# A change to a kernel

A Trainium2 kernel in Tile for eight cores. Each change is traced through the code before it is run; then its result is given, and at the end why.

## The inputs

From the reference program:

~~~python
kernel_name = 'mk_sandwich_d2_jaxref_r8_82e15a'
~~~

The reference program's inputs, by name, type and shape, before any split over the cores:

~~~text
L0_attn_x: bfloat16 [4, 1024, 128]
L0_attn_Wq: bfloat16 [128, 128]
L0_attn_Wk: bfloat16 [128, 128]
L0_attn_Wv: bfloat16 [128, 128]
L0_attn_Wo: bfloat16 [128, 128]
L0_ffn_centroids: bfloat16 [8, 128]
L0_ffn_ln_g: bfloat16 [8, 128]
L0_ffn_ln_b: bfloat16 [8, 128]
L0_ffn_w1: bfloat16 [8, 512, 128]
L0_ffn_b1: bfloat16 [8, 512]
L0_ffn_w2: bfloat16 [8, 128, 512]
L0_ffn_b2: bfloat16 [8, 128]
L1_attn_W_qkv: bfloat16 [128, 384]
L1_attn_b_qkv: bfloat16 [384]
L1_attn_W_proj: bfloat16 [128, 128]
L1_attn_b_proj: bfloat16 [128]
L1_ffn_ln_scale: bfloat16 [128]
L1_ffn_ln_bias: bfloat16 [128]
L1_ffn_attn_w: bfloat16 [128, 128]
L1_ffn_attn_b: bfloat16 [128]
L1_ffn_gate_w: bfloat16 [8, 128]
L1_ffn_w1: bfloat16 [8, 128, 512]
L1_ffn_b1: bfloat16 [8, 512]
L1_ffn_w2: bfloat16 [8, 512, 128]
L1_ffn_b2: bfloat16 [8, 128]
L1_ffn_next_w: bfloat16 [128, 128]
L1_ffn_next_b: bfloat16 [128]
~~~

## The kernel

This version passes the check below. Parts that the changes do not touch are left out, as marked.

~~~python
import numpy as np
from concourse import mybir
import concourse.bass as bass
from concourse.replica_groups import get_hbm_peer
A = mybir.ActivationFunctionType
OP = mybir.AluOpType
F16 = mybir.dt.float16
F32 = mybir.dt.float32
BF = mybir.dt.bfloat16
EPS = 1e-5
SC = 8 ** -0.5
T_A = float(np.log(0.85 / 0.15))
T_B = float(np.log(0.95 / 0.05))
T_C = float(np.log(0.25 / 0.75))
T_D = float(np.log(0.1 / 0.9))
def input_shard_spec():
    return {
        "L0_attn_x": (("core_a", "core_b"), None, None),
        "L1_ffn_w1": ("core_b", None, None),
        "L1_ffn_b1": ("core_b", None),
        "L1_ffn_w2": ("core_b", None, None),
        "L1_ffn_b2": ("core_b", None),
    }
def _tables():
# ... lines 25 to 28 left out
    cs = np.stack([np.tile(np.cos(e).T, (16, 1)), np.tile(np.sin(e).T, (16, 1))], 1)
# ... lines 30 to 48 left out
def kernel(tc, ins, outs):
    nc = tc.nc
    out = outs[0]
    cs_np, b16_np, delta_np, rowm_np = _tables()
    cs_d = nc.inline_tensor(cs_np, name="cs_tab")
    b16_d = nc.inline_tensor(b16_np, name="b16_tab")
    dl_d = nc.inline_tensor(delta_np, name="dl_tab")
    rm_d = nc.inline_tensor(rowm_np, name="rm_tab")
    with tc.sbuf_pool(name="cst", bufs=1) as cp, tc.sbuf_pool(name="wk", bufs=3) as wp, \
         tc.psum_pool(name="ps", bufs=1) as pp:
        body(tc, nc, ins, out, cs_d, b16_d, dl_d, rm_d, cp, wp, pp)
def body(tc, nc, ins, out, cs_d, b16_d, dl_d, rm_d, cp, wp, pp):
    V, S, G, T = nc.vector, nc.scalar, nc.gpsimd, nc.tensor
    x_d = ins["L0_attn_x"][0]
    def ct(shape, dt, name):
        return cp.tile(shape, dt, name=name)
    def pst(shape, dt=F32, tag="m", bufs=3):
        return pp.tile(shape, dt, name="ps_" + tag, tag=tag, bufs=bufs)
    def wt(shape, dt, name, bufs=3):
        return wp.tile(shape, dt, name=name, tag=name, bufs=bufs)
# ... lines 69 to 90 left out
    def row(r, ap):
        n = ap.shape[0]
        nc.sync.dma_start(rows[r:r + n, :], ap)
# ... lines 94 to 132 left out
    ET = mybir.EngineType
    with tc.manual_schedule(engines={ET.PE, ET.Activation, ET.DVE, ET.Pool}):
        compute(**{k: v for k, v in locals().items() if k not in ("k",)})
class Clock:
    def __init__(self):
        self.free, self.cur = {}, None
    def add(self, e, dur):
        s = self.cur
        st = self.free.get(e, 0.0)
        if s is not None:
            st = max(st, s.end + (0.06 if s.eng == e else 0.17))
        self.free[e] = st + dur
        if s is not None:
            s.end, s.eng = st + dur, e
def _n(ap):
    n = 1
    for d in ap.shape[1:]:
        n *= d
    return n
class Timed:
    def __init__(self, eng, name, clock):
        self.eng, self.name, self.clock = eng, name, clock
    def __getattr__(self, op):
        f = getattr(self.eng, op)
        if not callable(f) or op == "partition_id":
            return f
        def call(*a, **k):
            out = a[0] if a else k.get("out")
            if out is not None and hasattr(out, "shape"):
                n = _n(out)
                if self.name == "D":
                    if op in ("bn_stats", "reduce_max", "tensor_reduce"):
                        n = _n(a[1])
                    half = op == "tensor_scalar" and out.dtype == F16 and a[1].dtype == F16
                    d = 0.08 + n * (0.00026 if half else 0.00104) + (0.06 if op == "scalar_tensor_tensor" else 0.0)
                elif self.name == "A":
                    d = 0.16 + n * 0.00072
                else:
                    d = 0.345 + 0.16 * n if OP.pow in list(a) + list(k.values()) else 0.14 + n * 0.0034
                self.clock.add(self.name, d)
            return f(*a, **k)
        return call
class CountPE:
    def __init__(self, eng, clock):
        self.eng, self.cols, self.us, self.clock = eng, 0.0, 0.0, clock
    def matmul(self, out, lhsT, rhs, **kw):
        n = 1
        for d in out.shape[1:]:
            n *= d
        self.cols += n * lhsT.shape[0] / 128
        self.clock.add("P", max(n * 0.000513, 0.027) + (0.1 if lhsT.shape[0] < 128 else 0.0))
        self.us += max(n / 1950 * (0.5 if lhsT.shape[0] == 32 else 1.0), 0.027)
        return self.eng.matmul(out, lhsT=lhsT, rhs=rhs, **kw)
    def transpose(self, out, in_, ident):
        self.cols += out.shape[1] * in_.shape[0] / 128
        self.clock.add("P", out.shape[1] * 0.000513)
        self.us += out.shape[1] / 1950
        return self.eng.transpose(out, in_, ident)
def compute(tc, nc, out, cp, wp, pp, V, S, G, T, ct, pst, wt, x_sb, wn, b16, ident, identb, cs, par, rows, w1T, w2T, b1n, b2p,
            brow, b1L1, delta4, wqkv, wproj, awT, w1b, w2b, rowm, pid, **_):
    clock = Clock()
    T = CountPE(T, clock)
    V, S, G = Timed(V, "D", clock), Timed(S, "A", clock), Timed(G, "G", clock)
# ... lines 196 to 220 left out
    def stats(mv, src):
        st = wt([128, 6], F32, "bnst", 6)
        V.bn_stats(st[:], src)
        V.bn_aggr(mv, st[:])
# ... lines 225 to 228 left out
    live, slive, freed, sfreed = [0], [0], [], []
    def after(times, n):
        for _ in range(n):
            if times:
                at = times.pop(0)
                if clock.cur is not None:
                    clock.cur.end = max(clock.cur.end, at)
    def room(n=1):
        while live[0] + n > 3:
            yield 0.05
        live[0] += n
        after(freed, n)
    def sroom():
        while slive[0] >= 2:
            yield 0.05
        slive[0] += 1
        after(sfreed, 1)
    def free(n=1):
        live[0] -= n
        if clock.cur is not None:
            freed.extend([clock.cur.end] * n)
    def sfree():
        slive[0] -= 1
        if clock.cur is not None:
            sfreed.append(clock.cur.end)
    def prep_stats(ks):
        for k in ks:
            stats(mv[:, k], x_sb[:, k // 2, k % 2])
        n = len(ks)
        ve = wt([128, 8], F32, "ve")
        V.tensor_scalar(ve[:, 0:n], mv[:, ks[0]:ks[0] + n, 1], EPS, None, OP.add)
        G.tensor_tensor(rs[:, ks[0]:ks[0] + n], ve[:, 0:n], pw[:, 0:n], OP.pow)
    def prep(g):
        first = g <= 1
        C = S.copy if first else V.tensor_copy
# ... lines 264 to 285 left out
        yield 0.6
        t3 = wt([128, 2, 128], F16, "t3")
        csv = cs[:, g].rearrange("p i (k q) -> p i q k", q=2)[:, :, bass.ds(par, 1), :].rearrange("p i o k -> p i (o k)")
        V.tensor_tensor(t3[:], qv[:, 0:2], csv, OP.mult)
        yield from room()
        kp = pst([128, 2, 256])
        T.matmul(kp[:, 0], lhsT=wqk[:, 0, 0:128], rhs=xnT[:, gs], start=True, stop=True)
        T.matmul(kp[:, 1], lhsT=wqk[:, 0, 128:256], rhs=xnT[:, gs], start=True, stop=True)
        C(va[:, 2 * g:2 * g + 2, :, 0:8], qv[:, 2:4].rearrange("p k (h d) -> p k h d", d=8))
        free()
        yield 0.7
        E = V if first else G
        t2 = wt([128, 2, 256], F16, "t2")
        qr = wt([128, 128], F16, "qr")
        V.tensor_tensor(t2[:], kp[:], cs[:, g], OP.mult)
        free()
        E.tensor_tensor(qr[:], t3[:, 0], t3[:, 1], OP.add)
        for j in range(4):
            js = slice(32 * j, 32 * j + 32)
            (V if first or j < 2 else G).tensor_tensor(kz[js, j, gs], t2[js, 0], t2[js, 1], OP.add)
        yield 0.8
        if first:
            for c in range(4):
                if c < 2:
                    V.tensor_scalar(qc[:, g, c], qr[:], mk[:, c:c + 1], None, OP.mult)
                else:
                    S.activation(qc[:, g, c], qr[:], A.Copy, scale=mk[:, c:c + 1])
        else:
            G.tensor_tensor(qc[:, g], qr[:].unsqueeze(1).to_broadcast([128, 4, 128]), mk[:].unsqueeze(2).to_broadcast([128, 4, 128]), OP.mult)
        yield 1.5
    x1 = ct([128, 4, 128], F32, "x1")
    otile = {}
    last_pv = {}
    def units(g):
        kbs = [2 * g, 2 * g + 1] + list(range(2 * g))
        return [(g, kb, hf, i == len(kbs) - 1 and hf == 1, i == 0 and hf == 0) for i, kb in enumerate(kbs) for hf in range(2)]
    obank = [None, 144]
    def new_o(g):
        obank[0] = pst([128, 512], tag="o", bufs=1)
        T.matmul(obank[0][:], lhsT=zer[:, 0:128], rhs=zer[:], start=True, stop=False, skip_group_check=True)
        otile[g] = obank[0][:, 0:144].rearrange("p (h d) -> p h d", d=9)
    def fill(n):
        n = int(n)
        while n > 64:
            c = obank[1]
            m = min(n, 512 - c)
            T.matmul(obank[0][:, c:c + m], lhsT=zer[:, 0:128], rhs=zer[:, 0:m], start=False, stop=False, skip_group_check=True)
            n -= m
    def scores(u):
        g, kb, hf = u[:3]
        n = 64 if kb == 2 * g + 1 else 128
        st = pst([128, 2, 512], tag="st", bufs=2)
        diag = kb >= 2 * g
        for jj in range(2):
            j = 2 * hf + jj
            T.matmul(st[:, jj, 0:4 * n], lhsT=kz[:, j, 128 * kb:128 * kb + 128],
                     rhs=qc[:, g, :, 128 - n:128], start=True, stop=not diag)
        if diag:
            for jj in range(2):
                T.matmul(st[:, jj, 0:4 * n].rearrange("p (c q) -> p c q", c=4)[:, :, 0:64], lhsT=identb,
                         rhs=cmn[:].unsqueeze(1).to_broadcast([128, 4, 64]), start=False, stop=True)
        return st
    def expo(u, st):
        g, kb, hf = u[:3]
        n = 64 if kb == 2 * g + 1 else 128
        pt = wt([128, 2, 512], BF, "pt", 4)
        S.activation(pt[:, :, 0:4 * n], st[:, :, 0:4 * n], A.Exp, scale=SC)
        return pt
    def pvmm(u, pt):
        g, kb, hf, last = u[:4]
        n = 64 if kb == 2 * g + 1 else 128
        if g not in otile:
            new_o(g)
        o = otile[g]
        for c in range(4):
            for jj in range(2):
                h = 4 * (2 * hf + jj) + c
                T.matmul(o[128 - n:128, h, :], lhsT=pt[:, jj, n * c:n * c + n], rhs=va[:, kb, h, :],
                         start=False, stop=(last and c == 3 and jj == 1), skip_group_check=True)
    def rstd(src, tagm, n=1):
        m = wt([128, 2], F32, tagm + "m")
        stats(m[:], src)
        e = wt([128, 2], F32, tagm + "e")
        V.tensor_scalar(e[:, 0:1], m[:, 1:2], EPS, None, OP.add)
        G.tensor_tensor(e[:, 1:2], e[:, 0:1], pw[:, 0:1], OP.pow)
        return m, e
    cT = ct([128, 128], F32, "cT")
    cT16 = ct([128, 16], F16, "cT16")
    w1g = ct([128, 8, 512], F16, "w1g")
    def prep2():
        yield from room()
        tp = pst([128, 128], BF)
        T.transpose(tp[:], rows[:], identb)
        yield 0.5
        V.tensor_copy(cT[:], tp[:])
        V.tensor_copy(cT16[:, 0:8], cT[:, 0:8])
        free()
        V.tensor_copy(lnbM[:, 0:136:17], cT[:, 16:24])
        yield 0.8
        for e in range(8):
            V.tensor_scalar(w1g[:, e], w1T[:, e], cT[:, 8 + e:9 + e], None, OP.mult)
            yield 0.5
        yield from room()
        bp = pst([16, 512])
        for e in range(8):
            T.matmul(bp[:], lhsT=lnbM[:, 16 * e:16 * e + 16], rhs=w1T[:, e], start=(e == 0), stop=(e == 7))
            if e % 2:
                yield 0.6
        yield 1.2
        V.tensor_tensor(b1p[0:8].rearrange("p t f -> p (t f)"), bp[0:8], b1n[:], OP.add)
        free()
        yield 0.5
    ctot = ct([128, 4], F32, "ctot")
    zc = ct([128, 1], F32, "zc")
    G.memset(zc[:], 0.0)
    def shift(m, r, old, g, n):
        c = wt([128, 2], F32, "shc")
        G.tensor_tensor(c[:, 0:n], m, r, OP.mult)
        G.tensor_tensor(ctot[:, g:g + n], old, c[:, 0:n], OP.subtract)
    x2 = ct([128, 4, 128], F32, "x2")
    x3T = ct([128, 513], F16, "x3T")
    past = set()
    rcs = ct([128, 4, 16], F32, "rcs")
    def stage2(g, slow=None):
        tail = g == 3 and slow is None
        xout, tout, side = slow or (x2[:, g], x3T[:, 128 * g:128 * g + 128], par)
        C = S.copy if tail else V.tensor_copy
        o = otile[g]
        rc = rcs[:, g]
        V.reciprocal(rc, o[:, :, 8])
        on = wt([128, 16, 8], F16, "on")
        V.tensor_tensor(on[:], o[:, :, 0:8], rc.unsqueeze(2).to_broadcast([128, 16, 8]), OP.mult)
        yield 0.7
        yield from room()
        tp = pst([128, 128], F16)
        T.transpose(tp[:], on[:].rearrange("p h d -> p (h d)"), ident[:])
        yield 0.35
        oT = wt([128, 128], F16, "oT")
        C(oT[:], tp[:])
        free()
        yield 0.4
        yield from room()
        ao = pst([128, 128])
        T.matmul(ao[:], lhsT=oT[:], rhs=wvo[:, 1], start=True, stop=True)
        yield 0.35
        m, e = rstd(ao[:], "l1")
        yield 1.5
        V.scalar_tensor_tensor(x1[:, g], ao[:], e[:, 1:2], x_sb[:, g, bass.ds(side, 1)].rearrange("p o d -> p (o d)"), OP.mult, OP.add)
        free()
        shift(m[:, 0:1], e[:, 1:2], zc[:], g, 1)
        yield 0.65
        m = wt([128, 2], F32, "l2m")
        stats(m[:], x1[:, g])
        e2 = wt([128, 3], F32, "l2e")
        V.tensor_scalar(e2[:, 0:1], m[:, 1:2], EPS, None, OP.add)
        V.tensor_scalar(e2[:, 1:3], m[:, 1:2].to_broadcast([128, 2]), 1.0 + EPS, EPS * EPS, OP.mult, OP.add)
        r = wt([128, 3], F32, "l2r")
        G.tensor_tensor(r[:], e2[:], pw[:, 8:11], OP.pow)
        yield 1.8
        z = wt([128, 128], F16, "z")
        V.tensor_scalar(z[:], x1[:, g], m[:, 0:1], r[:, 1:2], OP.subtract, OP.mult)
        rho = wt([128, 1], F32, "rho")
        V.tensor_tensor(rho[:], r[:, 0:1], r[:, 2:3], OP.mult)
        yield 0.45
        yield from room()
        tp = pst([128, 128], F16)
        T.transpose(tp[:], z[:], ident[:])
        yield 0.35
        zT = wt([128, 128], F16, "zT")
        C(zT[:], tp[:])
        free()
        xs = wt([128, 128], F16, "xs")
        G.tensor_scalar(xs[:], z[:], rho[:, 0:1], None, OP.mult)
        yield 0.4
        yield from room()
        while not weights.done:
            yield 0.05
        af = pst([128, 8])
        T.matmul(af[:], lhsT=zT[:], rhs=cT16[:, 0:8], start=True, stop=True)
        yield 0.3
        mx = wt([128, 4], F32, "mx")
        V.reduce_max(mx[:, 0:1], af[:], axis=mybir.AxisListType.X)
        w16 = w16s[g % 2]
        V.tensor_scalar(w16[:, 0:8], af[:], mx[:, 0:1], None, OP.is_equal)
        free()
        V.tensor_tensor(mx[:, 1:2], mx[:, 0:1], rho[:, 0:1], OP.mult)
        yield 0.5
        while slow is None and g >= 1 and g - 1 not in past:
            yield 0.05
        zTe = wt([128, 8, 128], F16, "zTe", 2)
        yield from room()
        M = pst([128, 4, 128])
        for e in range(4):
            T.matmul(M[:, e], lhsT=w16[:, e:e + 1].to_broadcast([128, 128]), rhs=ident[:], start=True, stop=True)
        S.activation(mx[:, 2:3], mx[:, 1:2], A.Exp, scale=-1.0)
        yield 0.5
        V.tensor_tensor(zTe[:, 0:4], M[:], zT[:].unsqueeze(1).to_broadcast([128, 4, 128]), OP.mult)
        free()
        yield from room()
        M = pst([128, 4, 128])
        for e in range(4):
            T.matmul(M[:, e], lhsT=w16[:, 4 + e:5 + e].to_broadcast([128, 128]), rhs=ident[:], start=True, stop=True)
        yield 0.6
        V.tensor_tensor(zTe[:, 4:8], M[:], zT[:].unsqueeze(1).to_broadcast([128, 4, 128]), OP.mult)
        free()
        V.tensor_scalar(mx[:, 3:4], mx[:, 2:3], 1.0, None, OP.add)
        V.reciprocal(mx[:, 2:3], mx[:, 3:4])
        V.tensor_scalar(w16[:, 8:16], w16[:, 0:8], mx[:, 2:3], None, OP.mult)
        w32 = wt([128, 8], F32, "w32")
        V.tensor_scalar(w32[:], w16[:, 0:8], mx[:, 2:3], None, OP.mult)
        yield 0.9
        yield from room()
        h = pst([128, 4, 128])
        hs = [wt([128, 2, 128], F16, "hs", 4) for _ in range(2)]
        ohT = wt([128, 128], F16, "ohT")
        for t in range(4):
            for e in range(8):
                T.matmul(h[:, t], lhsT=w1g[:, e, 128 * t:128 * t + 128], rhs=zTe[:, e], start=(e == 0 and t == 0), stop=False, skip_group_check=True)
            if t == 0:
                yield from room()
                tp2 = pst([128, 128], F16)
                T.transpose(tp2[:], w16[:], ident[:])
                C(ohT[:], tp2[:])
                free()
            if t < 3 and not tail:
                yield 0.5
            if t == 3:
                for t_ in range(4):
                    T.matmul(h[:, t_], lhsT=b1p[:, t_], rhs=ohT[:], start=False, stop=(t_ == 3), skip_group_check=True)
        yield 0.4
        if tail:
            V.tensor_scalar(hs[0][:], h[:, 0:2], 0.0, None, OP.max)
            S.activation(hs[1][:], h[:, 2:4], A.Relu)
        else:
            for i in range(2):
                V.tensor_scalar(hs[i][:], h[:, 2 * i:2 * i + 2], 0.0, None, OP.max)
        free()
        past.add(g)
        yield 0.8
        if g >= 2 and slow is None:
            ys = []
            for i in range(2):
                yield from room()
                y = pst([128, 4, 128])
                for t in range(4):
                    T.matmul(y[:].rearrange("p e d -> p (e d)"), lhsT=hs[t // 2][:, t % 2], rhs=w2T[:, t, 4 * i:4 * i + 4].rearrange("p e d -> p (e d)"), start=(t == 0), stop=(t == 3))
                yield 0.9
                ya, yb = [wt([128, 2, 128], F16, n, 4) for n in ("ysa", "ysb")]
                for e in range(2):
                    S.activation(ya[:, e], y[:, e], A.Copy, scale=w32[:, 4 * i + e:4 * i + e + 1])
                if tail:
                    V.tensor_tensor(yb[:], y[:, 2:4], w32[:, 4 * i + 2:4 * i + 4].unsqueeze(2).to_broadcast([128, 2, 128]), OP.mult)
                else:
                    for e in range(2):
                        S.activation(yb[:, e], y[:, 2 + e], A.Copy, scale=w32[:, 4 * i + 2 + e:4 * i + e + 3])
                ys += [ya[:, 0], ya[:, 1], yb[:, 0], yb[:, 1]]
                free()
            yield 0.6
            yield from room()
            os_ = pst([128, 128])
            T.matmul(os_[:], lhsT=ident[:], rhs=xs[:], start=True, stop=False)
            T.matmul(os_[:], lhsT=ohT[:], rhs=b2p[:], start=False, stop=False)
            for e in range(8):
                T.matmul(os_[:], lhsT=ident[:], rhs=ys[e], start=False, stop=(e == 7))
            yield 0.6
            held = True
        else:
            yield from room()
            os_ = pst([128, 128])
            T.matmul(os_[:], lhsT=ohT[:], rhs=b2p[:], start=True, stop=True)
            yield 0.4
            acc = wt([128, 128], F32, "yacc")
            V.tensor_tensor(acc[:], os_[:], xs[:], OP.add)
            free()
            for i in range(2):
                yield from room()
                y = pst([128, 4, 128])
                for t in range(4):
                    T.matmul(y[:].rearrange("p e d -> p (e d)"), lhsT=hs[t // 2][:, t % 2], rhs=w2T[:, t, 4 * i:4 * i + 4].rearrange("p e d -> p (e d)"), start=(t == 0), stop=(t == 3))
                yield 1.1
                for e in range(4):
                    na = wt([128, 128], F32, "yacc")
                    V.scalar_tensor_tensor(na[:], y[:, e], w32[:, 4 * i + e:4 * i + e + 1], acc[:], OP.mult, OP.add)
                    acc = na
                    if e == 1:
                        yield 0.7
                free()
            yield 0.8
            os_ = acc
            held = False
        m, e = rstd(os_[:], "l3")
        yield 1.5
        V.scalar_tensor_tensor(xout, os_[:], e[:, 1:2], x1[:, g], OP.mult, OP.add)
        if held:
            free()
        shift(m[:, 0:1], e[:, 1:2], ctot[:, g:g + 1], g, 1)
        yield 0.65
        m, e = rstd(xout, "l4")
        yield 1.5
        xn3 = wt([128, 128], F16, "xn3")
        V.tensor_scalar(xn3[:], xout, m[:, 0:1], e[:, 1:2], OP.subtract, OP.mult)
        yield 0.4
        yield from room()
        tp = pst([128, 128], F16)
        T.transpose(tp[:], xn3[:], ident[:])
        yield 0.35
        C(tout, tp[:])
        free()
        yield 0.4
    x3oA = ct([128, 256], F16, "x3oA")
    x3oM = ct([128, 128], F16, "x3oM")
    x3oB = ct([128, 129], F16, "x3oB")
    sending = [False]
    def exchange(cols, dst, stream):
        while sending[0]:
            yield 0.05
        sending[0] = True
        with tc.collective(replica_groups=[list(range(8))], shared_outs=[dst[:]], sems=1, stream=stream) as cc:
            for arm in tc.SwitchCoreId([mybir.EngineType.Pool], n=128):
                peer = get_hbm_peer(arm.pa)
                cc.remote_dma(dst[:], x3T[:, cols], remote_sem=cc.sems[0], pid=peer.peer_pid,
                              routing_id=peer.peer_routing_id, dma_engine_mask=peer.peer_dma_mask)
            yield -2.2
            cc.wait_inc(cc.sems[0], 16, acquire=[dst[:]])
        sending[0] = False
        yield 0.2
    wvp = ct([128, 128], F16, "wvp")
    prb = ct([128, 128], F32, "prb")
    awg = ct([128, 128], F16, "awg")
    ab = ct([128, 1], F32, "ab")
    nrow = ct([1, 4, 128], F16, "nrow")
    def consts():
        wvT = ct([128, 128], BF, "wvT")
        yield from room()
        tpv = pst([128, 128], BF)
        T.transpose(tpv[:], wqkv[:, 256:384], identb)
        yield 0.8
        V.tensor_copy(wvT[:], tpv[:])
        free()
        b16T = ct([128, 6], BF, "b16T")
        V.tensor_copy(b16T[:, 0:1], cT[:, 58:59])
        V.tensor_copy(b16T[:, 1:2], cT[:, 60:61])
        V.tensor_copy(b16T[:, 2:6], cT[:, 62:66])
        V.tensor_scalar(awg[:], awT[:, 0], cT[:, 59:60], None, OP.mult)
        yield 0.8
        yield from room()
        pv = pst([128, 128])
        T.matmul(pv[:], lhsT=wvT[:], rhs=wproj[:], start=True, stop=True)
        yield 0.8
        V.tensor_copy(wvp[:], pv[:])
        free()
        yield from room()
        pb = pst([1, 128])
        T.matmul(pb[:], lhsT=b16T[:, 0:1], rhs=wproj[:], start=True, stop=True)
        yield 0.8
        prow = ct([1, 128], F16, "prow")
        V.tensor_tensor(prow[:], pb[:], brow[:, 128:256], OP.add)
        free()
        yield 0.8
        yield from room()
        pb2 = pst([128, 128])
        T.matmul(pb2[:], lhsT=ones[0:1, :], rhs=prow[:], start=True, stop=True)
        yield 0.8
        V.tensor_copy(prb[:], pb2[:])
        free()
        yield from room()
        ap_ = pst([128, 1])
        T.matmul(ap_[:], lhsT=awT[:, 0], rhs=b16T[:, 1:2], start=True, stop=True)
        yield 0.8
        V.tensor_tensor(ab[:], ap_[:], cT[:, 61:62], OP.add)
        free()
        yield from room()
        nb = pst([1, 4, 128])
        for g in range(4):
            T.matmul(nb[:, g], lhsT=b16T[:, 2 + g:3 + g], rhs=awT[:, 1], start=True, stop=True)
        yield 0.8
        V.tensor_tensor(nrow[:], nb[:], brow[:, 0:128].unsqueeze(1).to_broadcast([1, 4, 128]), OP.add)
        free()
        yield 0.8
    q3 = ct([128, 512], F16, "q3")
    k3 = ct([128, 8, 128], F16, "k3")
    pj = []
    npv = [0, 0]
    def pj_init(hf):
        if hf == 0:
            obank[0] = bk = pst([128, 512], tag="o", bufs=1)
            obank[1] = 258
            T.matmul(bk[:], lhsT=zer[:, 0:128], rhs=zer[:], start=True, stop=False, skip_group_check=True)
        else:
            yield from room()
            bk = pst([128, 512])
            T.matmul(bk[:, 0:258], lhsT=zer[:, 0:128], rhs=zer[:, 0:258], start=True, stop=False, skip_group_check=True)
        pj.append(bk[:, 0:258].rearrange("p (g d) -> p g d", g=2))
        yield 0.3
    def s3q(c0, n, dve=False):
        yield from room()
        qp = pst([128, 512])
        T.matmul(qp[:, 0:n], lhsT=wqkv[:, 0:128], rhs=x3T[:, c0:c0 + n], start=True, stop=True)
        yield 0.3
        if dve:
            V.tensor_scalar(q3[:, c0:c0 + n], qp[:, 0:n], cT[:, 56:57], None, OP.add)
        else:
            S.activation(q3[:, c0:c0 + n], qp[:, 0:n], A.Identity, bias=cT[:, 56:57])
        free()
        yield 0.1
    def s3kv(src, b0, n, dve=False):
        yield from room()
        kp = pst([128, 512])
        T.matmul(kp[:, 0:n], lhsT=wqkv[:, 128:256], rhs=src, start=True, stop=True)
        yield 0.3
        kd = k3[:, b0:b0 + n // 128].rearrange("p b k -> p (b k)")
        if dve:
            V.tensor_scalar(kd, kp[:, 0:n], cT[:, 57:58], None, OP.add)
        else:
            S.activation(kd, kp[:, 0:n], A.Identity, bias=cT[:, 57:58])
        free()
        yield from room()
        vp = pst([128, 4, 128])
        for k in range(n // 128):
            T.matmul(vp[:, k], lhsT=src[:, 128 * k:128 * k + 128], rhs=wvp[:], start=True, stop=True)
        yield 0.4
        V.tensor_tensor(v3[:, b0:b0 + n // 128, 0:128], vp[:, 0:n // 128], prb[:].unsqueeze(1).to_broadcast([128, n // 128, 128]), OP.add)
        free()
        yield 0.1
    def unit(nb_, w, segs):
# ... lines 711 to 716 left out
        W = nb_ * w
        def tl(name, dt=F16):
            t = wt([128, 1024], dt, name, 4)
            return t[:, 0:W], (t[:, 0:W] if nb_ == 1 else t[:, 0:W].rearrange("p (a b) -> p a b", a=nb_))
# ... lines 721 to 752 left out
    def in_range(dst, r, lim):
        n = r.shape[1]
        a = wt([128, 64], F32, "rga")
        V.tensor_scalar(a[:, 0:n], r, 1.0 / lim, None, OP.is_ge)
        b = wt([128, 64], F32, "rgb")
        V.scalar_tensor_tensor(b[:, 0:n], r, lim, a[:, 0:n], OP.is_le, OP.mult)
        V.tensor_reduce(dst, b[:, 0:n], axis=mybir.AxisListType.X, op=OP.min)
# ... lines 760 to 778 left out
    def lnstat2(src):
        m = wt([128, 2, 2], F32, "s4m", 8)
        for i in range(2):
            stats(m[:, i], src[:, i, 0:128])
        return m
# ... lines 784 to 866 left out
        m = lnstat2(gl)
        e = wt([128, 4], F32, "s4f")
        V.tensor_scalar(e[:, 0:2], m[:, :, 1], EPS, None, OP.add)
        G.tensor_tensor(e[:, 2:4], e[:, 0:2], pw[:, 0:2], OP.pow)
        yield 1.6
        gc = wt([128, 2, 128], F16, "gc4")
        for i in range(2):
            V.tensor_scalar(gc[:, i], gl[:, i], m[:, i, 0:1], None, OP.subtract)
        dst = wt([128, 2, 128], BF, "late") if slow else fins[hf]
        for i in range(2):
            V.scalar_tensor_tensor(dst[:, i], gc[:, i], e[:, 2 + i:3 + i], xc[:, i], OP.mult, OP.add)
        if slow:
            G.tensor_copy(fins[hf][:], dst[:])
        yield 1.0
    def row_softmax(st, n, scale, flat):
        mx = wt([128, 2], F32, "tmx")
        V.reduce_max(mx[:, 0:1], flat, axis=mybir.AxisListType.X)
        V.tensor_scalar(mx[:, 1:2], mx[:, 0:1], -scale, None, OP.mult)
        p = wt([128, 1024], BF, "p3", 4)
        S.activation(p[:, 0:n], flat, A.Exp, bias=mx[:, 1:2], scale=scale)
        return p
    def row_pv(p, nb_, dst, rhs, last):
        for b0 in range(0, nb_, 4):
            bn = min(4, nb_ - b0)
            tp = pst([128, 4, 128], BF)
            for b in range(bn):
                T.transpose(tp[:, b], p[:, 128 * (b0 + b):128 * (b0 + b) + 128], identb)
            pT = wt([128, 4, 128], BF, "tmt", 1)
            V.tensor_copy(pT[:, 0:bn], tp[:, 0:bn])
            for b in range(bn):
                T.matmul(dst, lhsT=pT[:, b], rhs=rhs(b0 + b), start=False, stop=(last and b0 + b == nb_ - 1), skip_group_check=True)
    def true_max():
        x2o = ct([128, 128], F32, "x2o")
        for side in (1, 0):
            parx = (pid + side) % 2
            for g in range(4):
                gs = slice(256 * g, 256 * g + 256)
                sel = lambda ap: ap.rearrange("p (k q) -> p q k", q=2)[:, bass.ds(parx, 1), :].rearrange("p o k -> p (o k)")
                qv = pst([128, 2, 128])
                T.matmul(qv[:, 0], lhsT=wqk[:, 1, 0:128], rhs=sel(xnT[:, gs]), start=True, stop=True)
                T.matmul(qv[:, 1], lhsT=wqk[:, 1, 128:256], rhs=sel(xnT[:, gs]), start=True, stop=True)
                t3 = wt([128, 2, 128], F16, "t3")
                for i in range(2):
                    V.tensor_tensor(t3[:, i], qv[:, i], sel(cs[:, g, i]), OP.mult)
                qr = wt([128, 128], F16, "qr")
                V.tensor_tensor(qr[:], t3[:, 0], t3[:, 1], OP.add)
                qm = wt([128, 4, 128], F16, "qm", 1)
                for c in range(4):
                    V.tensor_scalar(qm[:, c], qr[:], mk[:, c:c + 1], None, OP.mult)
                new_o(g)
                n = 256 * g + 256
                for h in range(16):
                    st = pst([128, 2, 512], tag="st", bufs=2)
                    flat = st[:].rearrange("p a b -> p (a b)")[:, 0:n]
                    for b, k0 in enumerate(range(0, n, 512)):
                        kn = min(512, n - k0)
                        diag = k0 + kn == n
                        T.matmul(st[:, b, 0:kn], lhsT=qm[:, h % 4], rhs=kz[:, h // 4, k0:k0 + kn], start=True, stop=not diag)
                        if diag:
                            T.matmul(st[:, b, kn - 256:kn], lhsT=identb, rhs=rowm[:, bass.ds(parx, 1)].rearrange("p o k -> p (o k)"), start=False, stop=True)
                    p = row_softmax(st, n, SC, flat)
                    row_pv(p, n // 128, otile[g][:, h, :], lambda b, h=h: va[:, b, h, :], h == 15)
                if side == 0:
                    drain(stage2(g, (x2[:, g], x3T[:, 128 * g:128 * g + 128], parx)))
                else:
                    drain(stage2(g, (x2o[:], x3oA[:, 128 * g:128 * g + 128] if g < 2 else x3oM[:] if g == 2 else x3oB[:, 0:128], parx)))
        drain(s3q(0, 512))
        drain(s3kv(x3T[:, 0:512], 0, 512))
        drain(s3kv(x3oA[:], 4, 256))
        drain(s3kv(x3oM[:], 6, 128))
        drain(s3kv(x3oB[:, 0:128], 7, 128))
        pj.clear()
        drain(pj_init(0))
        drain(pj_init(1))
        for g in range(4):
            st = pst([128, 2, 512], tag="st", bufs=2)
            for b in range(2):
                T.matmul(st[:, b], lhsT=q3[:, 128 * g:128 * g + 128], rhs=k3[:, 4 * b:4 * b + 4].rearrange("p b k -> p (b k)"), start=True, stop=True)
            s = wt([128, 1024], F32, "tms", 1)
            S.activation(s[:], st[:].rearrange("p a b -> p (a b)"), A.Copy, scale=SC)
            f = wt([128, 1024], F32, "tmf", 1)
            a = wt([128, 1024], F16, "mm0", 4)
            V.tensor_scalar(f[:], s[:], T_D, 0.2, OP.is_ge, OP.mult)
            for thr, op, c in ((T_C, OP.is_ge, 0.7), (T_A, OP.is_gt, 0.5), (T_B, OP.is_gt, 0.5)):
                V.tensor_scalar(a[:], s[:], thr, c, op, OP.mult)
                V.tensor_tensor(f[:], f[:], a[:], OP.add)
            V.scalar_tensor_tensor(f[:], f[:], 0.1, s[:], OP.add, OP.mult)
            p = row_softmax(None, 1024, 1.0, f[:])
            row_pv(p, 8, pj[g // 2][:, g % 2], lambda b: v3[:, b], g % 2 == 1)
        for hf in range(2):
            drain(stage4(hf, True))
    def drain(gen):
        for _ in gen:
            pass
    class Stream:
        def __init__(self, gen, t, prio=0.0):
            self.gen, self.ready, self.done, self.prio = gen, t, False, prio
            self.end, self.eng, self.hops = t, None, 0
        def hop(self, t, modelled=False):
            clock.cur = self
            self.hops += 1
            try:
                y = next(self.gen)
                if y < 0:
                    self.end -= y
                    y = -y
                self.ready = t + y
                if modelled:
                    self.ready = self.ready if y == 0.05 else self.end + 0.1
            except StopIteration:
                self.done = True
            clock.cur = None
    def step(active, t):
        for s_ in list(active):
            if s_.ready <= t and not s_.done:
                s_.hop(t)
            if s_.done:
                active.remove(s_)
    def finish_(s_):
        for i in range(400):
            if s_.done:
                return
            step(active, t + 0.25 * i)
        raise RuntimeError("a stream does not finish")
    new_o(0)
    fill(5000)
    V.tensor_copy(ident[:], identb)
    V.tensor_copy(mk[:], b16[:, 384:388])
    prep_stats([0, 1])
    wps = pst([128, 2, 256])
    for a in range(2):
        T.matmul(wps[:, a], lhsT=wn[:, a], rhs=b16[:, 0:256], start=True, stop=True)
    S.copy(wqk[:], wps[:])
    def wtrans(a):
        yield from room()
        wps2 = pst([128, 128], BF)
        T.transpose(wps2[:], wn[:, 2 + a], identb)
        (V.tensor_copy if a else S.copy)(wvo[:, a], wps2[:])
        free()
    def chain(*gens):
        for gen in gens:
            yield from gen
    def prologue():
        yield 1.2
        yield from wtrans(0)
        yield 0.1
        prep_stats([2, 3])
        G.memset(w16s[0][:], 0.0)
        G.memset(w16s[1][:], 0.0)
        G.memset(b1p[:], 0.0)
        G.memset(kz[:, :, 512:1024], 0.0)
        yield 2.0
        V.tensor_copy(cmn[:], b16[:, 256:384].rearrange("p (q i) -> p q i", q=2)[:, bass.ds(par, 1), :].rearrange("p o i -> p (o i)"))
        yield 1.5
        prep_stats([4, 5])
    preps = {0: Stream(prep(0), -5.0), 1: Stream(prep(1), -2.6), 2: Stream(prep(2), 1.0), 3: Stream(prep(3), 5.0)}
    active = [preps[0], Stream(prologue(), -5.0), preps[1]]
    t = -5.2
    fill(300)
    while not preps[0].done:
        c0 = T.cols
        step(active, t)
        fill(220 - (T.cols - c0))
        t += 0.2
    active += [preps[2], preps[3]]
    us = [u for g in range(4) for u in units(g)]
    st = scores(us[0])
    t = 0.0
    for e in "PADG":
        clock.free[e] = 0.0
    clock.free["P"] = 0.6
    freed.clear()
    sfreed.clear()
    for x in active:
        x.end = max(x.ready, 0.0)
    weights = Stream(prep2(), 5.0, -0.5)
    active.append(weights)
    s2 = {}
    handles = {}
    def start(name, gen, prio=0.0):
        active.append(Stream(gen, t, prio))
        handles[name] = active[-1]
    def hop_one(limit):
        s_ = min(active, key=lambda a: a.ready - a.prio, default=None)
        if s_ is None or s_.ready - s_.prio > limit:
            return False
        s_.hop(max(s_.ready, 0.0), True)
        if s_.done:
            active.remove(s_)
        return True
    main = Stream(None, 0.6)
    for x in preps.values():
        x.prio = 0.6
    consts_ = [None]
    for i, u in enumerate(us):
        g = u[0]
        clock.cur = main
        pt = expo(u, st)
        clock.cur = None
        eend = main.end
        if i == 3:
            prep_stats([6, 7])
        if i + 1 < len(us):
            ng = us[i + 1][0]
            while ng in preps and not preps[ng].done:
                p_ = preps[ng]
                if p_.ready > clock.free["P"] + 0.3 and hop_one(p_.ready):
                    continue
                p_.hop(p_.ready, True)
                if p_.done:
                    active.remove(p_)
            st = scores(us[i + 1])
            send = clock.free["P"]
        while clock.free["P"] < eend + 1.6 and hop_one(eend - 0.1):
            pass
        gap = eend - clock.free["P"]
        if gap > 0.3:
            fill(gap * 1000)
        clock.cur = main
        pvmm(u, pt)
        clock.cur = None
        main.end, main.eng = max(send, eend - 0.17), None
        t = eend
        if u[3]:
            s2[g] = Stream(stage2(g), clock.free["P"] + 0.1, 0.2)
            active.append(s2[g])
            if g == 0:
                drain(wtrans(1))
        if consts_[0] is None and weights.done and g >= 1:
            consts_[0] = Stream(consts(), t, -0.5)
            active.append(consts_[0])
        if "xa" not in handles and 1 in s2 and s2[1].done and consts_[0] is not None and consts_[0].done:
            start("xa", chain(exchange(slice(0, 256), x3oA, "pairA"), s3kv(x3oA[:], 4, 256, True)), -0.3)
            start("own", chain(s3q(0, 256, True), s3kv(x3T[:, 0:256], 0, 256, True)), -0.3)
    t0 = t
    done = lambda *ns: all(n in handles and handles[n].done for n in ns)
    def own(c0, b0):
        src = x3T[:, c0:c0 + 128]
        yield from room()
        qk = pst([128, 2, 128])
        T.matmul(qk[:, 0], lhsT=wqkv[:, 0:128], rhs=src, start=True, stop=True)
        T.matmul(qk[:, 1], lhsT=wqkv[:, 128:256], rhs=src, start=True, stop=True)
        yield 0.3
        S.activation(q3[:, c0:c0 + 128], qk[:, 0], A.Identity, bias=cT[:, 56:57])
        V.tensor_scalar(k3[:, b0], qk[:, 1], cT[:, 57:58], None, OP.add)
        free()
        yield from room()
        vp = pst([128, 128])
        T.matmul(vp[:], lhsT=src, rhs=wvp[:], start=True, stop=True)
        yield 0.3
        V.tensor_tensor(v3[:, b0, 0:128], vp[:], prb[:], OP.add)
        free()
        yield 0.1
    def flag():
        in_range(x3T[:, 512:513], rcs[:].rearrange("p g h -> p (g h)"), 1e25)
        yield 0.1
    plan = [
        ("pj", lambda: True, pj_init(0)),
        ("xa", lambda: s2[1].done and consts_[0].done, chain(exchange(slice(0, 256), x3oA, "pairA"), s3kv(x3oA[:], 4, 256))),
        ("own", lambda: s2[1].done and consts_[0].done, chain(s3q(0, 256), s3kv(x3T[:, 0:256], 0, 256))),
        ("U1", lambda: done("xa", "own", "pj"), unit(2, 512, [(0, 0, 0, 0, 256), (0, 256, 1, 0, 256), (1, 0, 4, 0, 256), (1, 256, 5, 0, 256)])),
        ("pj1", lambda: done("own2", "xa", "own"), pj_init(1)),
        ("own2", lambda: s2[2].done, own(256, 2)),
        ("xm", lambda: s2[2].done, chain(exchange(slice(256, 384), x3oM, "pairM"), s3kv(x3oM[:], 6, 128))),
        ("U2", lambda: done("own2", "xa", "pj1"), unit(1, 896, [(0, 0, 2, 0, 384), (0, 384, 0, 256, 128), (1, 0, 1, 256, 128), (1, 128, 4, 256, 128), (1, 256, 5, 256, 128)])),
        ("U3", lambda: done("xm", "U2"), unit(1, 384, [(0, 0, 6, 0, 384)])),
        ("own3", lambda: s2[3].done, own(384, 3)),
        ("flag", lambda: s2[3].hops >= 2, flag()),
        ("xb", lambda: s2[3].done and done("flag"), chain(exchange(slice(384, 513), x3oB, "pairB"), s3kv(x3oB[:, 0:128], 7, 128))),
        ("B1", lambda: done("own3", "xm", "U1", "pj1"), unit(1, 896, [((128 * i) // 512, (128 * i) % 512, kb, 384, 128) for i, kb in enumerate((0, 1, 2, 3, 4, 5, 6))])),
        ("B2", lambda: done("own3", "own2", "own", "pj1"), unit(1, 384, [(0, 0, 3, 0, 384)])),
        ("C", lambda: done("xb", "own3", "own2", "own", "pj1"), unit(1, 512, [(0, 0, 7, 0, 512)])),
    ]
    plan = [x for x in plan if x[0] not in handles]
    prios = {"own3": 0.6, "xb": 0.6, "B1": 0.5, "B2": 0.3, "C": 0.5, "h0": 0.2}
    if consts_[0] is None:
        finish_(weights)
        consts_[0] = Stream(consts(), t, 0.5)
        active.append(consts_[0])
    s2[3].prio = 1.2
    s2[2].prio = 0.4
    def run(until):
        nonlocal t
        for _ in range(100000):
            if until():
                return
            for x in list(plan):
                if x[1]():
                    start(x[0], x[2], prios.get(x[0], 0.0))
                    plan.remove(x)
            s_ = min(active, key=lambda a: a.ready - a.prio)
            gap = s_.ready - clock.free["P"]
            if frate[0] and gap > 0.3:
                fill(gap * frate[0])
            t = max(t, s_.ready) if s_.prio == 0 else t
            s_.hop(max(s_.ready, 0.0), True)
            if s_.done:
                active.remove(s_)
                t = max(t, s_.end)
        raise RuntimeError("the streams do not finish")
    run(lambda: not plan and not active)
    S.activation(warm[:], pw[:, 0:1], A.Gelu)
    frate[0] = 1200
    start("h0", stage4(0))
    start("h1", stage4(1))
    start("ok", verdict())
    run(lambda: done("h0") and done("h1") and done("ok"))
    ok = nc.values_load(oki[:], engines=(mybir.EngineType.PE, mybir.EngineType.Activation, mybir.EngineType.DVE, mybir.EngineType.Pool), min_val=0, max_val=128)
    with tc.If(ok < 128):
        true_max()
    ov = out.rearrange("c (g p q) d -> g p c (q d)", g=4, q=2)
    every = [ct([128, 2, 8, 128], BF, f"every{hf}") for hf in range(2)]
    with tc.collective(replica_groups=[list(range(8))], shared_outs=[ev[:] for ev in every], sems=2, stream="out") as cc:
        for hf in range(2):
            inc = cc.remote_dma_broadcast_einops(every[hf][:], fins[hf][:],
                                                 remote_sem=cc.sems[hf], repeat="R p g d -> S p g R d")
        for hf in range(2):
            cc.wait_inc(cc.sems[hf], inc, acquire=[every[hf][:]])
    for g in range(4):
        [nc.sync, nc.scalar][g % 2].dma_start(ov[g], every[g // 2][:, g % 2].rearrange("p (c q) d -> p c (q d)", q=2))
~~~

## The check

Each version is built for the chip and then run in the instruction-level simulator with its race detector on. The run must end, and the outputs must be finite and agree with the reference within bounds. A version can fail by a data race, a semaphore race, a deadlock, NaN or inf, wrong values, a read of memory that it has not written, or a refusal by the build. The simulator fills memory that was never written with NaN and refuses most reads of bytes that still belong to an earlier tile. Tile gives a tile its slot at its first write; tiles of one tag take their slots in the order in which the code first writes them, while other ready work may be reordered; a deadlock over slots is found when the kernel is built. The race detector takes semaphore waits and drains, with what follows from them, as order. Queue order serves between TensorE's matmuls and transposes, except in the row-tile case below; on another engine it does not order a compute instruction's write after an earlier compute instruction's read, whatever the distance. It also counts as data races, when nothing orders them, two engines on one PSUM bank and 32-partition quadrant, reads included; two matmuls from different row tiles of one tiling mode into one bank and quadrant; and two Pool instructions in which different Q7 cores both read or both write the same 16 partitions, the cores being counted from each operand's start partition. A wait on an engine's compute instruction covers its earlier compute instructions. Most reads of SBUF or PSUM bytes last written under another tensor's name are refused, padding included.

## Change 1, to the kernel above

~~~diff
--- before.py
+++ after.py
@@ -458,7 +458,7 @@
         G.tensor_scalar(xs[:], z[:], rho[:, 0:1], None, OP.mult)
         yield 0.4
         yield from room()
-        while not weights.done:
+        while weights.hops < 4:
             yield 0.05
         af = pst([128, 8])
         T.matmul(af[:], lhsT=zT[:], rhs=cT16[:, 0:8], start=True, stop=True)
@@ -494,6 +494,8 @@
         w32 = wt([128, 8], F32, "w32")
         V.tensor_scalar(w32[:], w16[:, 0:8], mx[:, 2:3], None, OP.mult)
         yield 0.9
+        while weights.hops < 12:
+            yield 0.05
         yield from room()
         h = pst([128, 4, 128])
         hs = [wt([128, 2, 128], F16, "hs", 4) for _ in range(2)]
@@ -510,6 +512,8 @@
             if t < 3 and not tail:
                 yield 0.5
             if t == 3:
+                while not weights.done:
+                    yield 0.05
                 for t_ in range(4):
                     T.matmul(h[:, t_], lhsT=b1p[:, t_], rhs=ohT[:], start=False, stop=(t_ == 3), skip_group_check=True)
         yield 0.4
@@ -1039,7 +1043,7 @@
     sfreed.clear()
     for x in active:
         x.end = max(x.ready, 0.0)
-    weights = Stream(prep2(), 5.0, -0.5)
+    weights = Stream(prep2(), 4.0, 0.5)
     active.append(weights)
     s2 = {}
     handles = {}
@@ -1077,7 +1081,7 @@
                     active.remove(p_)
             st = scores(us[i + 1])
             send = clock.free["P"]
-        while clock.free["P"] < eend + 1.6 and hop_one(eend - 0.1):
+        while clock.free["P"] < eend + 2.5 and hop_one(eend - 0.1):
             pass
         gap = eend - clock.free["P"]
         if gap > 0.3:
@@ -1093,7 +1097,7 @@
             if g == 0:
                 drain(wtrans(1))
         if consts_[0] is None and weights.done and g >= 1:
-            consts_[0] = Stream(consts(), t, -0.5)
+            consts_[0] = Stream(consts(), t, 0.0)
             active.append(consts_[0])
         if "xa" not in handles and 1 in s2 and s2[1].done and consts_[0] is not None and consts_[0].done:
             start("xa", chain(exchange(slice(0, 256), x3oA, "pairA"), s3kv(x3oA[:], 4, 256, True)), -0.3)
~~~

### Trace

1. Hunks, in order.
 - `stage2`: the guard before `af` (PSUM tag "m") becomes `weights.hops < 4`; it covers `cT16`.
 - `stage2`: a new wait `weights.hops < 12` before `h`; it covers `w1g`.
 - `stage2`: a new wait on `weights.done` at `t == 3`, with `h` held; it covers `b1p`.
 - `weights` becomes a stream at 4.0 with prio 0.5.
 - The hop bound goes from 1.6 to 2.5 before `pvmm`, so more stream work can precede each PV; tags "o", "st" and "pt" are concerned.
 - `consts` prio goes from -0.5 to 0.0.

2. Hops of `prep2` with no room wait. Hop 1 transposes `rows`. Hop 2 writes `cT`, `cT16` and `lnbM`. Hops 3 to 10 write `w1g[:, 0]` to `w1g[:, 7]`. Hops 11 to 14 issue the `bp` matmuls in pairs, hop 15 passes `yield 1.2`, hop 16 writes `b1p`, and hop 17 ends. At 4 hops `cT16` is written with two to spare. At 12 hops `w1g` is whole, also with two to spare.

3. Does `room()` spoil the counts? Each blocked `yield 0.05` counts as a hop. Three blocked hops at the start let `hops >= 12` hold after only `w1g[:, 6]`, or earlier. The counts alone prove nothing then, and timing must cover it. `weights` enters at 4.0 with prio 0.5. Stage 0 begins after four exponentials (two near 0.9, two near 0.53) plus start-up, and passes two statistics chains with Pool pow (0.345 + 0.16 n each) before `af`. Then come reductions, two M tiles and products before `h`. The `w1g` ops cost roughly 0.61 each on DVE, so about 3 us in all. `w1g` should be traced several microseconds before `h`. This stays a small risk.

4. `b1p`: `V.tensor_tensor(b1p[0:8]...)` comes in hop 16, and the only reader follows `while not weights.done`. That closes exactly, whatever the room waits. In `true_max` the stream is long done with 17 or more hops, so none of the three loops yields there.

5. Can the wait with `h` held starve `bp`? `room` allows 3 live. Stage 0 holds one and has freed `tp2`. Stage 1 waits for `g - 1 not in past` with nothing live. Prep 3 may hold `qv` and ask for `kp`. With `weights` holding `bp` the total is 3, and `weights` then reaches its own `free()` without a further room. Two preps holding `qv` beside `h` would jam, but prep 2 must be done before the scores of `g == 2`, at about 9 us, ahead of `h`.

6. The PSUM content of `h`: `start` is only at e == 0, t == 0, and other streams write other banks. By the Trainium skill's PSUM page `first_mm` clears only its own bank and quadrants, so the partial sums of `h` survive the pause.

7. `w16s[g % 2]`: stage 2 rewrites the buffer of stage 0. Stage 2 starts only after 24 units, near 20 us, when stage 0 has long transposed it. `zTe` (2 slots) is still guarded by `past`.

8. The 2.5 bound. Tag "o" has one slot. `new_o(g+1)` runs in the first `pvmm` of the next group, so hop 1 of `stage2(g)` (`V.reciprocal`, `on`) must be traced before it, or at least not behind work that waits for PE instructions queued after it. The stream has ready = free["P"] + 0.1 and prio 0.2, and needs ready - prio <= eend - 0.1, thus old free["P"] <= next eend, about 0.9 later. Could PE be pushed further ahead than that? At the full 2.5 it could, and the slot cycle would then be a build deadlock. Streams are admitted only with readiness near `eend`, however, so PE normally leads by under a microsecond; bursts of `h` (0.53 per t) are spread over hops. The larger bound also lets a pending hop through in the next trip, which helps. It cannot be settled by hand, since part of `prep` is left out.

9. `consts` starts only once `weights.done`, so `cT` is written; its priority moves only order. All its tiles are single `ct` names.

10. Operands and engines are unchanged, and no storage is added. Data dependencies follow the traced order, which Tile turns into waits. The riskiest access is `w1g` read under a hop count, covered by ordering in time; next is the single "o" slot. The forecast is a pass, with deadlock over "o" as the chief alternative.

Verdict before the run: it passes the check (chance of passing: 69 in 100).

### Result

The version passed the check.

## Why change 1 passed

A near version deadlocked:

~~~text
concourse.bass_interp.DeadlockException: Deadlock detected!
Tile ps_o_934 (needed by I-935, InstMatmult from kernel.py::185) is waiting for a slot of tag 'o' of pool 'ps' (bufs=1); all of that tag's slots are held by ps_o_656.
If the tiles on a line above must be live at the same time, raise bufs= for their tag or give some of them another tag.
Core 0, ins I-936, InstMatmult from kernel.py::185 deadlocked waiting for instruction I-935, InstMatmult from kernel.py::185 to start in instruction I-936
Core 0, ins I-937, InstMatmult from kernel.py::185 deadlocked waiting for instruction I-936, InstMatmult from kernel.py::185 to start in instruction I-937
[cut]
~~~

From that version to this one:

~~~diff
--- before.py
+++ after.py
@@ -1082,5 +1082,5 @@
             st = scores(us[i + 1])
             send = clock.free["P"]
-        while clock.free["P"] < eend + 0.8 and hop_one(eend - 0.1):
+        while clock.free["P"] < eend + 2.5 and hop_one(eend - 0.1):
             pass
         gap = eend - clock.free["P"]
~~~

Tag 'o' has one slot (`tag="o", bufs=1`). When group g's last unit ends, `stage2(g)` joins `active`. Only the next trip's hop loop can trace its first hop, with `V.reciprocal(rc, o[:, :, 8])` and the `on` product, because that same trip then runs `pvmm`, whose `new_o` writes the next 'o' tile. `T.matmul(obank[0][:], ...)` needs the slot, and the slot is free only after the old tile's last reader. If those readers are traced later, behind work that waits for PE instructions queued after that matmul, the build has a cycle.

The loop's first test decides whether pending hops run: `while clock.free["P"] < eend + 2.5 and hop_one(eend - 0.1)`. With `eend + 0.8`, modelled PE time reaches the limit sooner. Scores, a forced prep or earlier streams can use it up, and the `stage2` hop is left out. The message fits this, though it does not name the old tile's readers: `ps_o_934` waits for a slot while `ps_o_656` holds it, and the next PE matmuls wait behind I-935. Which group, and which work used up the limit, is not printed. The slot rule comes from the message and the check's text. The only differing line is the bound, so 2.5 leaves room for the hop here. It is a modelled margin and no proof for other timings.

`w1g` under `hops < 12` rests on the same kind of timing; `b1p` is held exactly by `weights.done`.

On a chip. No chip run of this version is shown, and a pass in the simulator leaves that open.

The trace in hindsight. The forecast was right. Step 8 decided it: it found the single 'o' slot and the hop that should be traced before `new_o`. Its fear, "At the full 2.5 it could, and the slot cycle would then be a build deadlock", is a conditional that the run does not refute: a PE lead beyond the next `eend` would make `hop_one(eend - 0.1)` refuse the hop. 2.5 built, so no such lead closed the cycle here, while 0.8 deadlocked. The useful remark is its later one, that the larger bound "lets a pending hop through".

Step 3's "about 3 us in all" does not follow from its own figure: eight operations at roughly 0.61 make about 4.9. Step 9's "All its tiles are single `ct` names" is false: `consts` also takes `tpv`, `pv`, `pb`, `pb2`, `ap_` and `nb` from PSUM tag "m", each after `room()` and followed by `free()`.

Step 3 rested on estimated stream times, and step 8 on an estimate of PE's lead. The pass settles the slot doubt and the `w1g` doubt for this build's order only. The hop counts in step 2 recount correctly.

To carry over. When a trace-time bound decides whether a pending stream's hop is traced before a single-slot tag is rewritten, check that the old tile's last readers are traced before the new tile's first write; here lowering the bound was the danger, and raising it was not.
